# A change to a kernel

A Trainium2 kernel in raw Bass. Each change is traced through the code before it is run; then its result is given, and at the end why.

## The inputs

The reference program's inputs, by name, type and shape:

~~~text
x: float32 [4, 512, 256]
ctx_1024: float32 [4, 1601, 256]
L0_attn_qkv_w: float32 [256, 768]
L0_attn_qkv_b: float32 [768]
L0_attn_out_w: float32 [256, 256]
L0_attn_out_b: float32 [256]
L0_attn_g_attn: float32 [256]
L0_attn_b_attn: float32 [256]
L0_attn_g1: float32 [256]
L0_attn_b1: float32 [256]
L0_attn_g2: float32 [256]
L0_attn_b2: float32 [256]
L0_attn_w_ctx: float32 [256, 256]
L0_attn_w_x: float32 [256, 256]
L0_attn_b_inl: float32 [256]
L0_attn_ff_w1: float32 [256, 1024]
L0_attn_ff_b1: float32 [1024]
L0_attn_ff_w2: float32 [1024, 256]
L0_attn_ff_b2: float32 [256]
L0_xattn_Wq: float32 [256, 512]
L0_xattn_Wk: float32 [256, 512]
L0_xattn_Wv: float32 [256, 512]
L0_xattn_Wo: float32 [512, 256]
L0_xattn_bo: float32 [256]
L0_ffn_packed_weight: int32 [16384]
L0_ffn_weight_scale: float32 [1]
L0_ffn_bias: float32 [256]
L1_attn_W_dq: float32 [256, 64]
L1_attn_W_uq: float32 [64, 256]
L1_attn_W_dkv: float32 [256, 64]
L1_attn_W_uk: float32 [64, 256]
L1_attn_W_uv: float32 [64, 256]
L1_attn_W_o: float32 [256, 256]
L1_xattn_Uq: float32 [256, 128]
L1_xattn_Vq: float32 [256, 128]
L1_xattn_bq: float32 [256]
L1_xattn_Uk: float32 [256, 128]
L1_xattn_Vk: float32 [256, 128]
L1_xattn_bk: float32 [256]
L1_xattn_Uv: float32 [256, 128]
L1_xattn_Vv: float32 [256, 128]
L1_xattn_bv: float32 [256]
L1_xattn_Uo: float32 [256, 128]
L1_xattn_Vo: float32 [256, 128]
L1_xattn_bo: float32 [256]
L1_ffn_Wg: float32 [256, 6]
L1_ffn_bg: float32 [6]
L1_ffn_W1: float32 [6, 256, 512]
L1_ffn_b1: float32 [6, 512]
L1_ffn_W2: float32 [6, 512, 256]
L1_ffn_b2: float32 [6, 256]
L2_attn_log_A_real: float32 [64]
L2_attn_A_imag: float32 [64]
L2_attn_B: float32 [64, 256]
L2_attn_C: float32 [256, 64, 2]
L2_attn_D: float32 [256]
L2_attn_log_step: float32 [1]
L2_xattn_W: float32 [256, 512]
L2_xattn_b: float32 [256]
L2_ffn_base_W: float32 [256, 256]
L2_ffn_base_b: float32 [256]
L2_ffn_disc_mu: float32 [8, 256]
L2_ffn_disc_sigma: float32 [8, 256]
L2_ffn_down_W: float32 [8, 256, 64]
L2_ffn_down_b: float32 [8, 64]
L2_ffn_up_W: float32 [8, 64, 256]
L2_ffn_up_b: float32 [8, 256]
L2_ffn_conv_W: float32 [8, 256, 256]
L2_ffn_conv_b: float32 [8, 256]
L3_attn_qkv_w: float32 [256, 768]
L3_attn_qkv_b: float32 [768]
L3_attn_rq_w: float32 [256, 64]
L3_attn_rq_b: float32 [64]
L3_attn_rkv_w: float32 [256, 128]
L3_attn_rkv_b: float32 [128]
L3_attn_rout_w: float32 [64, 256]
L3_attn_rout_b: float32 [256]
L3_attn_out_w: float32 [256, 256]
L3_attn_out_b: float32 [256]
L3_attn_gl_w: float32 [16, 1]
L3_attn_gr_w: float32 [16, 1]
L3_xattn_Wq: float32 [256, 256]
L3_xattn_bq: float32 [256]
L3_xattn_Wk: float32 [256, 256]
L3_xattn_bk: float32 [256]
L3_xattn_Wv: float32 [256, 256]
L3_xattn_bv: float32 [256]
L3_xattn_Wo: float32 [256, 256]
L3_xattn_bo: float32 [256]
L3_ffn_w1: float32 [256, 1024]
L3_ffn_b1: float32 [1024]
L3_ffn_w2: float32 [1024, 256]
L3_ffn_b2: float32 [256]
~~~

## The kernel

This version passes the check below. Parts that the changes do not touch are left out, as marked.

~~~python
from contextlib import ExitStack, contextmanager
from dataclasses import dataclass, replace
import concourse.bass as bass
from concourse import mybir
F32 = mybir.dt.float32
BF16 = mybir.dt.bfloat16
I32 = mybir.dt.int32
ALU = mybir.AluOpType
ACT = mybir.ActivationFunctionType
AX = mybir.AxisListType
P = 128
B, S, D = 4, 512, 256
M = 1601
TT = S // P
# ... lines 15 to 26 left out
def stage(nc, *signals):
    with ExitStack() as held:
        last, used[:] = used[:], []
        turn = 1 - last[0][0] if last else 0
        sems = [held.enter_context(nc.semaphore(f"{s}_{turn}")) for s in signals]
        with nc.Block() as block:
            @block.sync
            def _(sp):
                for _turn, old, _held in last:
                    for s in old:
                        sp.sem_clear(s)
            yield (block, *sems)
        for _turn, _old, old_held in last:
            old_held.close()
        used.append((turn, sems, held.pop_all()))
# ... lines 42 to 70 left out
class Core:
    def __init__(self, nc, ctx):
# ... lines 73 to 82 left out
        sb16 = lambda name, shape: ctx.enter_context(nc.sbuf_tensor(name, shape, BF16))
# ... lines 84 to 99 left out
def constants_stage(core, x):
    nc = core.nc
    with ExitStack() as held:
        causal = held.enter_context(nc.sbuf_tensor(core.named("causal"), [P, 2, P], F32))
        with stage(nc, "filled", "x_loaded") as (block, filled, x_loaded):
# ... lines 105 to 120 left out
            def _(sp):
                for b in range(B):
                    sp.dma_start(core.x_all[:, b], x[b].rearrange("(t p) d -> p t d", p=P)).then_inc(x_loaded, 16)
                sp.wait_ge(x_loaded, 16 * B)
def load_stage(core, loads, zeroed=(), ones=()):
    nc = core.nc
    with stage(nc, "padding_zeroed", "loaded_by_sp", "loaded_by_act") as (block, padding_zeroed, by_sp, by_act):
# ... lines 128 to 136 left out
        def _(sp):
            if zeroed or ones:
                sp.wait_ge(padding_zeroed, len(zeroed) + len(ones))
            with nc.allow_non_contiguous_dma("biases and small tables, a value per partition"):
                for to, of in loads[0::2]:
                    sp.dma_start(to, of).then_inc(by_sp, 16)
            sp.wait_ge(by_sp, 16 * len(loads[0::2]))
# ... lines 144 to 215 left out
def norm_stage(core, source, out, add=None, total=None):
# ... lines 217 to 249 left out
def residual_norm(core, b, delta=None):
    delta = core.delta if delta is None else delta
    norm_stage(core, core.x[:], lambda t: core.x_all[:, bass.ds(b, 1), t].rearrange("p o d -> p (o d)"), add=delta[:], total=delta[:])
def out_of_bank(core, engine, to, scale=None, bias=None, func=None):
# ... lines 254 to 272 left out
def turned(core, source, to, rows=S, scale=None, bias=None, features=DT):
# ... lines 274 to 289 left out
def turned_back(core, source, evacuations, features=DT):
# ... lines 291 to 299 left out
def columns_out(core, weight, xT, to, n, m=P, bias=None, func=None, engines=("act", "dve")):
# ... lines 301 to 313 left out
def rows_out(core, xT, weight, n, cols, evacuation, bias_row=None):
    nc = core.nc
    jobs = []
    for t in range((n + P - 1) // P):
# ... lines 318 to 323 left out
        jobs.append(Job(multiply, *evacuation(t, r)))
# ... lines 325 to 343 left out
PARTS = 3
HEADS = 16
@dataclass
class Heads:
    k_parts: object
    q_parts: object
    v: object
    out: object
    heads: int
    at_once: int
    dh: int
    keys: int
    scale: float
    blocks: object
    valid: object = None
    lag: float = 1.9
    top: int = 0
def parts_stage(core, jobs):
    nc = core.nc
    pieces = [(x, parts, min(P, scratch.shape[1]), t) for x, parts, scratch in jobs for t in range(x.shape[1])]
    scratches = [scratch for x, _, scratch in jobs for _t in range(x.shape[1])]
    with stage(nc, "high_ready", "rest_ready", "middle_ready", "low_ready", "parts_stored") as (
            block, high_ready, rest_ready, middle_ready, low_ready, parts_stored):
        @block.scalar
# ... lines 368 to 388 left out
        def _(sp):
            for i, (x, parts, r, t) in enumerate(pieces):
                scratch = scratches[i]
                for part, ready in ((HIGH, high_ready), (MIDDLE, middle_ready), (LOW, low_ready)):
                    sp.wait_ge(ready, i + 1)
                    sp.dma_start(scratch[part, t * P:t * P + r], parts[0:r, part, t]).then_inc(parts_stored, 16)
            sp.wait_ge(parts_stored, 16 * PARTS * len(pieces))
def scratch_for(core, name, rows, n):
    return core.nc.dram_tensor(core.named(name), (PARTS, rows, n), BF16, kind="Internal").ap()
def load_batches(heads):
    cuts = [c for c in (0, 2, 6) if c < heads] + [heads]
    return [(x, y) for x, y in zip(cuts, cuts[1:]) if y > x]
def stacked_loads(engine, a, g, to, parts_of, side, semaphores):
    heads_of = parts_of.rearrange("c (h d) n -> c h d n", d=a.dh)
    for (h0, h1), loaded in zip(load_batches(a.at_once), semaphores):
        for term, rows in enumerate(STACKS[a.dh]):
            for r, parts in enumerate(rows):
                of = heads_of[parts[side], bass.ds(g * a.at_once + h0, h1 - h0)].rearrange("h d n -> d h n")
                engine.dma_start(to[r * a.dh:(r + 1) * a.dh, term, h0:h1], of).then_inc(loaded, 16)
def batch_loads(a):
    return 16 * sum(len(rows) for rows in STACKS[a.dh])
def value_slot(dh):
    return 32 if dh < 32 else dh
def copy_values(pool, a, g, vg, copied):
    KT = (a.keys + P - 1) // P
    full = KT if kt_rows(a.keys, KT - 1) == P else KT - 1
# ... lines 415 to 417 left out
    if full < KT:
        r = kt_rows(a.keys, KT - 1)
        pool.tensor_copy(vg[0:r, full], a.v[0:r, full, here]).then_inc(copied, 1)
def value_pieces(a):
    KT = (a.keys + P - 1) // P
    ragged = kt_rows(a.keys, KT - 1) < P
    return (1 if KT > 1 or not ragged else 0) + (1 if ragged else 0)
def attention_stage(core, a, g, bufs):
# ... lines 426 to 428 left out
    KT = (a.keys + P - 1) // P
# ... lines 430 to 432 left out
    qs, ks, og = bufs.qs, bufs.ks, bufs.og
# ... lines 434 to 439 left out
    for q in range(TT):
        bl = a.blocks(q)
        k0, k1 = bl[0][0] * P, min(a.keys, (bl[-1][0] + 1) * P)
        for i, c in enumerate(range(k0, k1, CHUNK)):
            head_chunks.append((q, i, c, min(CHUNK, k1 - c), [(kt, m) for kt, m, _ in bl if m is not None and c <= kt * P < c + CHUNK]))
            chunks_of_tile = max(chunks_of_tile, i + 1)
    CH = len(head_chunks)
    blocks = []
    for kt in range(KT):
        seen = [q for q in range(TT) if any(b[0] == kt for b in a.blocks(q))]
        masks = [(q, next(b[2] for b in a.blocks(q) if b[0] == kt)) for q in seen]
        blocks.append((kt, kt_rows(a.keys, kt), seen[0], len(seen), [(q, m) for q, m in masks if m is not None]))
    BL = len(blocks)
    first_block = [min(i for i, bl in enumerate(blocks) if bl[2] <= q < bl[2] + bl[3]) for q in range(TT)]
    last_block = [max(i for i, bl in enumerate(blocks) if bl[2] <= q < bl[2] + bl[3]) for q in range(TT)]
    order = sorted([(h + (i + 0.5) / CH, 0, h, i) for h in range(HB) for i in range(CH)] +
                   [(h + a.lag + (i + 0.5) / BL, 1, h, i) for h in range(HB) for i in range(BL)])
    plan = []
    turned, behind, outputs = 0, [], []
    for _, stream, h, i in order:
        if stream == 0:
            plan.append(("scores", h, i))
            if turned < h and i >= min(2, CH - 1):
                plan.append(("negative", turned, 0))
                turned += 1
        else:
            while turned <= h:
                plan.append(("negative", turned, 0))
                turned += 1
            plan.append(("shifted", h, i))
            if behind:
                plan.append(("values",) + behind[0])
                if outputs and behind[0][1] == 1 % BL:
                    plan.append(("output", outputs.pop(0), 0))
                if behind[0][1] == BL - 1:
                    outputs.append(behind[0][0])
            behind = [(h, i)]
    plan.append(("values",) + behind[0])
# ... lines 478 to 498 stand in the diff
            def split_maxima(h):
                pool.wait_ge(negative_copied, h + 1)
                if h >= 2:
                    pool.wait_ge(largest_loaded[h % 2], 16 * PARTS * (h // 2))
# ... lines 503 to 507 left out
            def sum_up(h, i):
                e = BL * h + i
                rows = blocks[i][1]
                sums, block_held = bufs.sums[:, h % 2], bufs.ring[:, e % RING]
                pool.wait_ge(exp_ready, e + 1)
                if i == 0:
                    if h >= 2:
                        pool.wait_ge(output_turned, h - 1)
                    pool.tensor_copy(sums, block_held).then_inc(summed, 1)
                else:
                    pool.wait_ge(summed, e)
                    pool.tensor_tensor(sums[0:rows], sums[0:rows], block_held[0:rows], ALU.add).then_inc(summed, 1)
            for what, h, i in plan:
                if what == "negative":
                    split_maxima(h)
                elif what == "values" and not side_by_side:
                    sum_up(h, i)
        @block.tensor
        def _(pe):
            def scores(h, i):
# ... lines 528 to 534 stand in the diff
                for o in range(0, w, BANK):
                    m = min(BANK, w - o)
                    inside = [(kt, mask) for kt, mask in masks if c + o <= kt * P < c + o + m]
                    out = core.psum[:, base + o:base + o + m]
                    for t in range(len(TERMS)):
                        last = nc.tensor.matmul(out, qs[0:stacked, t, h, q * P:(q + 1) * P], ks[0:stacked, t, h, c + o:c + o + m],
                                                start=(t == 0), stop=(t == len(TERMS) - 1 and not inside))
                    for j, (kt, mask) in enumerate(inside):
                        at = base + kt * P - c
                        last = nc.tensor.matmul(core.psum[:, at:at + kt_rows(a.keys, kt)], core.ident16[:], mask,
                                                start=False, stop=(j == len(inside) - 1))
                last.then_inc(scores_ready, 1)
            def shifted(h, i):
                e = BL * h + i
                kt, rows, q0, nq, masks = blocks[i]
                if i == 0:
                    pe.wait_ge(largest_loaded[h % 2], 16 * PARTS * (h // 2 + 1))
                if e >= 2:
                    pe.wait_ge(exp_ready, e - 1)
# ... lines 554 to 560 left out
                last.then_inc(shifted_ready, 1)
            def values(h, i):
                e = BL * h + i
                kt, rows, q0, nq, _ = blocks[i]
                pe.wait_ge(exp_ready, e + 1)
                if e == 0 and a.at_once < a.heads:
                    pe.wait_ge(v_copied, value_pieces(a))
                if i == 0 and h >= 1:
                    pe.wait_ge(output_copied, h)
# ... lines 570 to 574 left out
                else:
                    for half in range(2):
                        last = nc.tensor.matmul(core.bank(6)[half * dh:(half + 1) * dh, 0:HALF], vg[0:rows, kt, h],
                                                bufs.ring[0:rows, e % RING, half * HALF:(half + 1) * HALF],
                                                start=(i == 0), stop=(i == BL - 1))
                last.then_inc(values_added, 1)
            last_in_bank_7 = None
            for what, h, i in plan:
# ... lines 583 to 586 left out
                elif what == "values":
                    values(h, i)
                else:
                    if last_in_bank_7:
                        pe.wait_ge(*last_in_bank_7)
                    if what == "negative":
                        pe.wait_ge(negative_ready, h + 1)
                        nc.tensor.transpose(core.bank(7)[0:TT, 0:P], bufs.largest[:, h % 2], core.ident[:]).then_inc(negative_turned, 1)
                        last_in_bank_7 = (negative_copied, h + 1)
                    else:
                        pe.wait_ge(output_copied, h + 1)
                        if side_by_side:
                            last = nc.tensor.transpose(core.bank(7)[:, 0:P], bufs.output[:, 0:P], core.ident[:])
                        else:
                            pe.wait_ge(summed, BL * (h + 1))
                            for at in range(0, HALF, P):
                                nc.tensor.transpose(core.bank(7)[:, at:at + P], bufs.output[:, at:at + P], core.ident[:])
                            for q in range(TT):
                                last = nc.tensor.matmul(core.bank(7)[:, TT * dh + q:TT * dh + q + 1], bufs.sums[:, h % 2, q * P:(q + 1) * P],
                                                        core.ones[:, 0:1], start=True, stop=True)
                        last.then_inc(output_turned, 1)
# ... lines 608 to 614 stand in the diff
                    _, rows, _, nq, _ = blocks[i]
                    act.wait_ge(shifted_ready, e + 1)
                    if e >= RING:
                        act.wait_ge(values_added, e - RING + 1)
                        if not side_by_side:
                            act.wait_ge(summed, e - RING + 1)
                    nc.scalar.activation(bufs.ring[0:rows, e % RING, 0:nq * P], core.bank(4 + e % 2)[0:rows, 0:nq * P], ACT.Exp,
                                         scale=a.scale).then_inc(exp_ready, 1)
                elif what == "values" and i == BL - 1:
                    act.wait_ge(values_added, BL * (h + 1))
                    if h >= 1:
                        act.wait_ge(output_turned, h)
                    if side_by_side:
                        nc.scalar.copy(bufs.output[:, 0:P], core.bank(6)[:, 0:P]).then_inc(output_copied, 1)
                    else:
                        nc.scalar.copy(bufs.output[:], core.bank(6)[:, 0:HALF]).then_inc(output_copied, 1)
        @block.vector
        def _(dve):
            step = stepper(dve, dve_step)
            v = nc.vector
            for what, h, i in plan:
                if what == "scores":
                    n = CH * h + i
                    q, place, _, w, _ = head_chunks[i]
                    dve.wait_ge(scores_ready, n + 1)
                    base = (n % 2) * CHUNK
                    v.reduce_max(bufs.maxima[:, h % 2, q, place:place + 1], core.psum[:, base:base + w], AX.X).then_inc(maximum_taken, 1)
                    if i == CH - 1:
                        dve.wait_ge(maximum_taken, CH * (h + 1))
                        if h >= 2:
                            dve.wait_ge(negative_turned, h - 1)
                        v.tensor_reduce(bufs.largest[:, h % 2], bufs.maxima[:, h % 2, :, 0:chunks_of_tile], AX.X, ALU.max,
                                        negate=True).then_inc(negative_ready, 1)
# ... lines 648 to 652 left out
                elif what == "output":
                    dve.wait_ge(output_turned, h + 1)
# ... lines 655 to 658 left out
                    if not side_by_side:
# ... lines 660 to 664 left out
                        last.then_inc(out_kept, 1)
                    else:
                        v.tensor_tensor(og[:, :, h * dh:(h + 1) * dh], held[:, :, 0:dh],
                                        bufs.share[:].unsqueeze(2).to_broadcast([P, TT, dh]), ALU.mult).then_inc(out_kept, 1)
            if a.at_once < a.heads:
                dve.wait_ge(out_kept, HB)
# ... lines 671 to 687 left out
def attention_buffers(core, ctx, a):
    nc = core.nc
    KT = (a.keys + P - 1) // P
# ... lines 691 to 694 left out
    behind = stacked + PARTS <= P
    rows = stacked + PARTS if behind else P
    bufs = Buffers(qs=sb("qs", [rows, len(TERMS), HB, S], BF16), ks=sb("ks", [rows, len(TERMS), HB, a.keys], BF16),
                   ring=sb("ring", [P, 4, S]), output=sb("output", [P, P if dh < 32 else S // 2]),
                   maxima=sb("maxima", [P, 2, TT, 2]), largest=sb("largest", [P, 2, TT]), negative=sb("negative", [TT, 2, P]),
                   max_parts=sb("max_parts", [TT, 2, PARTS, P], BF16), share=sb("share", [P, TT]))
# ... lines 701 to 723 left out
def attention(core, a, bufs=None):
# ... lines 725 to 764 left out
    count = 20
    width = (keys + count - 1) // count
    return [(i, min(width, keys - i)) for i in range(0, keys, width)]
def top_attention_stage(core, a, bufs, exact_tile=None):
# ... lines 769 to 774 left out
    KT = (M_ + P - 1) // P
# ... lines 776 to 792 left out
    SLOTS = bufs.ks.shape[2] // GROUP
    query_batches = [(x, y) for x, y in ((0, GROUP), (GROUP, HB)) if y > x]
    with stage(nc, *[f"keys_{i}_loaded" for i in range(SLOTS)], "first_queries_loaded", "queries_loaded", "v_copied", "scores_ready", "scores_copied",
               "maximum_ready", "edge_ready", "edge_exp_ready", "low_ready", "exp_ready", "below_ready", "below_taken", "counted",
               "probs_ready", "checked", "probs_turned", "turned_copied", "values_ready", "output_copied", "output_turned", "out_kept",
               "segment_step", "round_step", "last_ready", "bound_ready", "dve_step") as (block, *sems):
        keys_loaded, queries_loaded = sems[:SLOTS], sems[SLOTS:SLOTS + 2]
        (v_copied, scores_ready, scores_copied, maximum_ready, edge_ready, edge_exp_ready, low_ready, exp_ready,
         below_ready, below_taken, counted, probs_ready, checked, probs_turned, turned_copied, values_ready, output_copied,
         output_turned, out_kept, segment_step, round_step, last_ready, bound_ready, dve_step) = sems[SLOTS + 2:]
        @block.sync
        def _(sp):
            keys_of = a.k_parts.rearrange("c (h d) n -> c d h n", d=dh)
            for i, h in enumerate(range(0, HB, GROUP)):
                if i >= SLOTS:
                    sp.wait_ge(scores_ready, NT * (h - (SLOTS - 1) * GROUP))
                at = (i % SLOTS) * GROUP
                here = bass.ds(exact_tile[0], 1) if exact else slice(h, h + GROUP)
                for r, parts in enumerate(stack):
                    sp.dma_start(bufs.ks[r * dh:(r + 1) * dh, 0, at:at + GROUP], keys_of[parts[0], :, here]).then_inc(keys_loaded[i % SLOTS], 16)
        @block.gpsimd
        def _(pool):
            if exact:
                full = M_ // P
                here = bass.ds(exact_tile[0], 1)
                pool.tensor_copy(vg[:, 0:full], a.v[:, 0:full, here]).then_inc(v_copied, 1)
                pool.tensor_copy(vg[0:M_ - full * P, full], a.v[0:M_ - full * P, full, here]).then_inc(v_copied, 1)
# ... lines 820 to 836 left out
        def _(pe):
            def scores(n):
                h, q = tiles[n]
                group = h // GROUP
                if q == 0 and h % GROUP == 0:
                    pe.wait_ge(keys_loaded[group % SLOTS], 16 * len(stack) * (group // SLOTS + 1))
                    if group < 2:
                        pe.wait_ge(queries_loaded[group], 16 * len(stack))
                if n >= 1:
                    pe.wait_ge(scores_copied if exact else exp_ready, n)
# ... lines 847 to 850 left out
                last.then_inc(scores_ready, 1)
# ... lines 852 to 862 left out
            def values(n):
                h, q = tiles[n]
                pe.wait_ge(turned_copied, TC * (n + 1))
                if n == 0 and exact:
                    pe.wait_ge(v_copied, 2)
                if q == 0 and h >= 1:
                    pe.wait_ge(output_copied, h)
# ... lines 870 to 874 left out
            def turn_output(h):
                pe.wait_ge(output_copied, h + 1)
                if h >= 1:
                    pe.wait_ge(out_kept, h)
                nc.tensor.transpose(core.bank(7)[:, 0:OUT], bufs.output[0:OUT], core.ident[0:OUT, 0:OUT]).then_inc(output_turned, 1)
# ... lines 880 to 890 left out
        def _(act):
            queries_of = a.q_parts.rearrange("c (h d) n -> c d h n", d=dh)
            for (h0, h1), loaded in zip(query_batches, queries_loaded):
                here = bass.ds(exact_tile[0], 1) if exact else slice(h0, h1)
                tokens = bass.ds(exact_tile[1] * P, P) if exact else slice(0, S)
                for r, parts in enumerate(stack):
                    act.dma_start(bufs.qs[r * dh:(r + 1) * dh, 0, h0:h1, 0:NT * P], queries_of[parts[1], :, here, tokens]).then_inc(loaded, 16)
# ... lines 898 to 907 left out
            def count_below(n):
                act.wait_ge(edge_ready, n + 1)
                act.wait_ge(exp_ready, n + 1)
# ... lines 911 to 926 left out
            for n in range(N + LAG + 1):
                if n < N:
                    if exact:
                        act.wait_ge(scores_ready, n + 1)
# ... lines 931 to 935 left out
                    nc.scalar.activation(bufs.exps[:, n % EXPS], bufs.below[:] if exact else scores_held, ACT.Exp, scale=a.scale,
                                         bias=bufs.negmax[:, n % 2:n % 2 + 1]).then_inc(exp_ready, 1)
# ... lines 938 to 943 left out
                if n >= LAG + 1 and (n - LAG) % NT == 0:
                    h = (n - LAG) // NT - 1
                    act.wait_ge(values_ready, NT * (h + 1))
                    if h >= 1:
                        act.wait_ge(output_turned, h)
                    nc.scalar.copy(bufs.output[0:OUT], core.bank(6)[0:OUT, 0:P]).then_inc(output_copied, 1)
        @block.vector
        def _(dve):
            step = stepper(dve, dve_step)
            v = nc.vector
            def take_maximum(n, best):
                if n >= 2:
                    dve.wait_ge(exp_ready if exact else edge_exp_ready, n - 1)
                v.tensor_scalar(bufs.negmax[:, n % 2:n % 2 + 1], best, -a.scale, None, ALU.mult).then_inc(maximum_ready, 1)
            def all_taken():
# ... lines 959 to 967 left out
                dve.wait_ge(exp_ready, 1)
                v.scalar_tensor_tensor(out=bufs.probs[:], in0=bufs.probs[:], scalar=TAKEN / 2, in1=bufs.exps[:, 0],
                                       op0=ALU.is_lt, op1=ALU.mult).then_inc(probs_ready, 1)
            def segment(n, i):
                if i == 0:
                    if n >= 2:
                        dve.wait_ge(edge_ready, n - 1)
                    dve.wait_ge(scores_ready, n + 1)
# ... lines 976 to 1019 left out
            def keep_output(h):
                dve.wait_ge(output_turned, h + 1)
                held = core.bank(7)[:, 0:OUT].rearrange("p (t s) -> p t s", s=slot)
                step(v.reciprocal(bufs.share[:, 0:NT], held[:, :, dh]))
                v.tensor_tensor(og[:, 0:NT, h * dh:(h + 1) * dh], held[:, :, 0:dh],
                                bufs.share[:, 0:NT].unsqueeze(2).to_broadcast([P, NT, dh]), ALU.mult).then_inc(out_kept, 1)
# ... lines 1026 to 1043 left out
            dve.wait_ge(out_kept, HB)
# ... lines 1045 to 1053 left out
def top_flag_stage(core, bufs):
    nc = core.nc
    n = bufs.wrong.shape[1]
    with stage(nc, "summed", "flag_ready") as (block, summed, flag_ready):
        @block.tensor
        def _(pe):
            nc.tensor.matmul(core.bank(0)[0:1, 0:n], core.ones[:, 0:1], bufs.wrong[:], start=True, stop=True).then_inc(summed, 1)
        @block.vector
        def _(dve):
            dve.wait_ge(summed, 1)
            nc.vector.tensor_copy(bufs.flags[:], core.bank(0)[0:1, 0:n]).then_inc(flag_ready, 1)
            dve.wait_ge(flag_ready, 1)
def top_attention(core, a):
    nc = core.nc
    KT = (a.keys + P - 1) // P
# ... lines 1069 to 1072 left out
    with ExitStack() as ctx:
        sb = lambda name, shape, dt=F32: ctx.enter_context(nc.sbuf_tensor(core.named(name), shape, dt))
        bufs = TopBuffers(
            qs=sb("qs", [stacked, 1, H, S], BF16), ks=sb("ks", [stacked, 1, 6, a.keys], BF16), vg=sb("vg", [P, KT, 1, value_slot(dh)]),
# ... lines 1077 to 1083 left out
        with stage(nc, "filled") as (block, filled):
            @block.vector
            def _(dve):
                for j in range(BEST):
                    nc.vector.memset(bufs.wanted[:, j:j + 1], a.keys - 2.0 * (a.top - (j + 1))).then_inc(filled, 1)
# ... lines 1089 to 1102 left out
        to = v[0:r, t, :, 0:dh]
# ... lines 1104 to 1115 left out
        parts_stage(core, [(self.x[k], self.parts[k], scratch[k]) for k in scratch])
def all_blocks(keys):
    return lambda q: [(kt, None, None) for kt in range((keys + P - 1) // P)]
def causal_blocks(core):
    return lambda q: [(kt, None, None) for kt in range(q)] + [(q, core.causal16[:], core.causalT16[:])]
def inputs_stage(core, b, ctx_in, rows, ctxT):
# ... lines 1122 to 1124 left out
    with stage(nc, *[f"context_{i}_loaded" for i in range(len(chunks))], "taken_by_dve", "taken_by_act", "turned_ready",
               "copied_by_act", "copied_by_dve") as (block, *sems):
        context_loaded = sems[:len(chunks)]
        taken_by_dve, taken_by_act, turned_ready, copied_by_act, copied_by_dve = sems[len(chunks):]
# ... lines 1129 to 1133 left out
        def _(sp):
            here = ctx_in[bass.ds(b, 1)]
            for (t, n, r), loaded in zip(chunks, context_loaded):
                if r == P:
                    sp.dma_start(rows[:, t:t + n], here[:, t * P:(t + n) * P].rearrange("o (t p) d -> p (o t) d", p=P)).then_inc(loaded, 16)
                else:
                    assert n == 1
                    sp.dma_start(rows[0:r, t], here[:, t * P:t * P + r].rearrange("o p d -> p (o d)")).then_inc(loaded, 16)
# ... lines 1142 to 1175 left out
def context_load(core, ctx_in, b, rows):
    nc = core.nc
    full = M // P
    with stage(nc, "context_loaded") as (block, context_loaded):
        @block.sync
        def _(sp):
            here = ctx_in[bass.ds(b, 1)]
            sp.dma_start(rows[:, 0:full], here[:, 0:full * P].rearrange("o (t p) d -> p (o t) d", p=P)).then_inc(context_loaded, 16)
            sp.dma_start(rows[0:M - full * P, full], here[:, full * P:M].rearrange("o p d -> p (o d)")).then_inc(context_loaded, 16)
            sp.wait_ge(context_loaded, 32)
def matrix(w, p=P):
    return w.rearrange("(k p) n -> p k n", p=p)
def l0_attn(core, w):
# ... lines 1189 to 1191 left out
    with ExitStack() as ctx:
# ... lines 1193 to 1201 left out
        v = sb("v", [P, TT, HEADS, value_slot(D // HEADS)])
        q_parts, k_parts = scratch_for(core, "q_parts", D, S), scratch_for(core, "k_parts", D, S)
# ... lines 1204 to 1209 left out
            (ff1[:], matrix(w["L0_attn_ff_w1"])), (ff1_b[:], columned(w["L0_attn_ff_b1"])),
            (ff2[:], matrix(w["L0_attn_ff_w2"])), (ff2_b[:], rowed(w["L0_attn_ff_b2"])),
        ], zeroed=[v[:]], ones=[v[:, :, :, 16]])
        y = sb("y", [P, TT, D])
        o, oT = sb("o", [P, TT, D]), sb("oT", [P, DT, S])
        attnT, drive = sb("attnT", [P, DT, S]), sb("drive", [P, DT, S])
        state, speed, rest, u = (sb(n, [P, DT, S]) for n in ("state", "speed", "rest", "u"))
        hT = sb("hT", [P, FF // P, S])
        heads = Heads(k_parts, q_parts, v, o, HEADS, HEADS, 16, S, 0.25, causal_blocks(core), lag=4.0)
        heads_buffers = attention_buffers(core, ctx, heads)
        with loop(nc, B) as b:
            take_stage(core, b)
            norm_stage(core, core.x[:], lambda t: y[:, t])
            product_stage(core, turned(core, y, core.xT, scale=gains["g_attn"], bias=gains["b_attn"]))
            with ExitStack() as early:
                split = Split(core, early, q=(DT, S), k=(DT, S))
# ... lines 1226 to 1228 left out
                split.store(core, q=q_parts, k=k_parts)
            attention(core, heads, heads_buffers)
# ... lines 1231 to 1238 left out
            with stage(nc, "rest_ready") as (block, rest_ready):
# ... lines 1240 to 1251 left out
def recurrence_stage(core, w_x, drive, state, speed, rest, u, step_size, steps):
# ... lines 1253 to 1256 left out
    with stage(nc, "products_ready", "summed", "tanh_ready", "speed_ready", "state_ready", "damped", "rest_ready") as (
# ... lines 1258 to 1268 left out
        def _(dve):
# ... lines 1270 to 1279 left out
            for i, cut in enumerate(turns):
# ... lines 1281 to 1283 left out
                v.tensor_tensor(u[:, :, cut], core.bank(i % CHUNKS)[:, 0:DT * W].rearrange("p (f n) -> p f n", n=W),
                                drive[:, :, cut], ALU.add).then_inc(summed, 1)
            update(len(turns) - 1)
        @block.scalar
        def _(act):
            for i in range(len(turns) + 1):
                if i < len(turns):
                    cut = turns[i]
                    act.wait_ge(summed, i + 1)
# ... lines 1293 to 1303 left out
def l0_xattn(core, w, ctx_in):
    nc = core.nc
    INNER = w["L0_xattn_Wq"].shape[1]
    with ExitStack() as ctx:
# ... lines 1308 to 1310 left out
        q_parts, k_parts = scratch_for(core, "q_parts", INNER, S), scratch_for(core, "k_parts", INNER, M)
# ... lines 1312 to 1381 left out
def l1_attn(core, w):
    nc = core.nc
    C = w["L1_attn_W_dq"].shape[1]
    with ExitStack() as ctx:
# ... lines 1386 to 1388 left out
        v = sb("v", [P, TT, HEADS, value_slot(D // HEADS)])
        q_parts, k_parts = scratch_for(core, "q_parts", D, S), scratch_for(core, "k_parts", D, S)
        wo = sb("wo", [P, DT, D])
        load_stage(core, [
            (w_dq[:], matrix(w["L1_attn_W_dq"])), (w_dkv[:], matrix(w["L1_attn_W_dkv"])),
            (w_uq[:], matrix(w["L1_attn_W_uq"], C)), (w_uk[:], matrix(w["L1_attn_W_uk"], C)),
            (w_uv[:], matrix(w["L1_attn_W_uv"], C)), (wo[:], matrix(w["L1_attn_W_o"])),
        ], zeroed=[v[:]], ones=[v[:, :, :, 16]])
        cqT, ckvT = sb("cqT", [C, 1, S]), sb("ckvT", [C, 1, S])
        o, oT = sb("o", [P, TT, D]), sb("oT", [P, DT, S])
        heads = Heads(k_parts, q_parts, v, o, HEADS, HEADS, 16, S, 0.25, causal_blocks(core), lag=4.0)
        heads_buffers = attention_buffers(core, ctx, heads)
        with loop(nc, B) as b:
            take_turned_stage(core, b)
            product_stage(core, [*columns_out(core, w_dq, core.xT, cqT, S, m=C), *columns_out(core, w_dkv, core.xT, ckvT, S, m=C)])
            with ExitStack() as early:
                split = Split(core, early, q=(DT, S), k=(DT, S))
                product_stage(core, [*columns_out(core, w_uq, cqT, split.x["q"], S), *columns_out(core, w_uk, ckvT, split.x["k"], S),
                                     *rows_out(core, ckvT, w_uv, S, D, values_into(core, v, 16))])
                split.store(core, q=q_parts, k=k_parts)
            attention(core, heads, heads_buffers)
# ... lines 1410 to 1412 left out
def l1_xattn(core, w, ctx_in):
# ... lines 1414 to 1416 left out
    with ExitStack() as ctx:
# ... lines 1418 to 1421 left out
        v, o = sb("v", [P, MT, HEADS, value_slot(16)]), sb("o", [P, TT, D])
# ... lines 1423 to 1436 left out
        q_parts, k_parts = scratch_for(core, "q_parts", D, S), scratch_for(core, "k_parts", D, M)
# ... lines 1438 to 1463 left out
def l1_ffn(core, w):
    nc = core.nc
    E, _, H = w["L1_ffn_W1"].shape
# ... lines 1467 to 1511 left out
def experts_stage(core, w1, b1, w2, b2, mix, mixT, hT):
    nc = core.nc
    E, HT = w1.shape[1], hT.shape[2]
    with stage(nc, "hidden_products", "hidden_ready", "out_products", "summed") as (
            block, hidden_products, hidden_ready, out_products, summed):
        @block.tensor
        def _(pe):
# ... lines 1519 to 1526 left out
            def output(e):
                pe.wait_ge(hidden_ready, HT * (e + 1))
                for t in range(TT):
                    pe.wait_ge(summed, TT * e + t + 1)
# ... lines 1531 to 1546 left out
        def _(dve):
            for t in range(TT):
                dve.wait_ge(out_products, t + 1)
                nc.vector.tensor_copy(core.delta[:, t], core.bank(4 + t)[:, 0:D]).then_inc(summed, 1)
            for e in range(E):
                for t in range(TT):
                    dve.wait_ge(out_products, TT * (e + 1) + t + 1)
                    dve.wait_ge(summed, TT * e + t + 1)
                    nc.vector.scalar_tensor_tensor(out=core.delta[:, t], in0=core.bank(4 + t)[:, 0:D], scalar=mix[:, t, e:e + 1],
                                                   in1=core.delta[:, t], op0=ALU.mult, op1=ALU.add).then_inc(summed, 1)
# ... lines 1557 to 1717 left out
    E, _, R = w["L2_ffn_down_W"].shape
# ... lines 1719 to 1808 left out
def l3_attn(core, w):
    nc = core.nc
    L, CH, HD = 64, S // 64, 16
    with ExitStack() as ctx:
# ... lines 1813 to 1817 left out
        v, rvr = sb("v", [P, TT, HEADS, value_slot(HD)]), sb("rvr", [L, 1, L // HD, value_slot(HD)])
        q_parts, k_parts = scratch_for(core, "q_parts", D, S), scratch_for(core, "k_parts", D, S)
        rq_parts, rk_parts = scratch_for(core, "rq_parts", L, S), scratch_for(core, "rk_parts", L, L)
# ... lines 1821 to 1823 left out
        some_key, some_chunk = sb("some_key", [P, TT]), sb("some_chunk", [P, TT])
        sb16 = lambda name, shape: ctx.enter_context(nc.sbuf_tensor(core.named(name), shape, BF16))
        before16, after16, chunks16 = sb16("before16", [P, P]), sb16("after16", [P, P]), sb16("chunks16", [P, TT, L])
        beforeT16, afterT16, chunksT16 = sb16("beforeT16", [P, P]), sb16("afterT16", [P, P]), sb16("chunksT16", [L, TT, P])
        qkv, qkv_b = w["L3_attn_qkv_w"], w["L3_attn_qkv_b"]
        load_stage(core, [
            (wq[:], matrix(qkv[:, 0:D])), (wk[:], matrix(qkv[:, D:2 * D])), (wv[:], matrix(qkv[:, 2 * D:3 * D])),
            (bq[:], columned(qkv_b[0:D])), (bk[:], columned(qkv_b[D:2 * D])), (bv[:], rowed(qkv_b[2 * D:3 * D])),
            (rq[:], matrix(w["L3_attn_rq_w"])), (rk[:], matrix(w["L3_attn_rkv_w"][:, 0:L])), (rv[:], matrix(w["L3_attn_rkv_w"][:, L:2 * L])),
            (rbq[:], columned(w["L3_attn_rq_b"], L)), (rbk[:], columned(w["L3_attn_rkv_b"][0:L], L)), (rbv[:], rowed(w["L3_attn_rkv_b"][L:2 * L])),
            (rout[:], matrix(w["L3_attn_rout_w"], L)), (rout_b[:], rowed(w["L3_attn_rout_b"])),
            (wo[:], matrix(w["L3_attn_out_w"])), (bo[:], rowed(w["L3_attn_out_b"])),
            (gl[:], spread_over(w["L3_attn_gl_w"].rearrange("a b -> (a b)"))), (gr[:], spread_over(w["L3_attn_gr_w"].rearrange("a b -> (a b)"))),
        ], zeroed=[v[:], rvr[:]], ones=[v[:, :, :, HD], rvr[:, :, :, HD]])
        with ExitStack() as early:
            eb = lambda name, shape: early.enter_context(nc.sbuf_tensor(core.named(name), shape, F32))
            square, chunks, chunksT = eb("square", [P, 4, P]), eb("chunks", [P, TT, L]), eb("chunksT", [L, TT, P])
            with stage(nc, "filled") as (block, filled):
                @block.gpsimd
                def _(pool):
                    for t, value in ((some_key, 1.0), (some_chunk, 1.0), (square, 0.0), (chunks, 0.0), (chunksT, 0.0)):
# ... lines 1845 to 1850 left out
                    for q in range(TT):
                        pool.affine_select(out=chunks[:, q], in_=chunks[:, q], compare_op=ALU.is_ge, fill=MASKED, base=q * P - CH, pattern=[[-CH, L]], channel_multiplier=1).then_inc(filled, 1)
                        pool.affine_select(out=chunksT[:, q], in_=chunksT[:, q], compare_op=ALU.is_ge, fill=MASKED, base=q * P - CH, pattern=[[1, P]], channel_multiplier=-CH).then_inc(filled, 1)
                    pool.affine_select(out=some_key[:, 0:1], in_=some_key[:, 0:1], compare_op=ALU.is_gt, fill=0.0, base=0, pattern=[[0, 1]], channel_multiplier=1).then_inc(filled, 1)
                    pool.affine_select(out=some_chunk[:, 0:1], in_=some_chunk[:, 0:1], compare_op=ALU.is_ge, fill=0.0, base=-CH, pattern=[[0, 1]], channel_multiplier=1).then_inc(filled, 1)
                    pool.wait_ge(filled, 11 + 2 * TT)
                    for to, of in ((before16, square[:, 0]), (after16, square[:, 1]), (beforeT16, square[:, 2]), (afterT16, square[:, 3]),
                                   (chunks16, chunks[:]), (chunksT16, chunksT[:])):
                        pool.tensor_copy(to[:], of).then_inc(filled, 1)
                    pool.wait_ge(filled, 17 + 2 * TT)
        def local_blocks(q):
            return ([(q - 1, after16[:], afterT16[:])] if q else []) + [(q, before16[:], beforeT16[:])]
        o, oT, pooledT = sb("o", [P, TT, D]), sb("oT", [P, DT, S]), sb("pooledT", [P, DT, L])
        lat, latT, remote = sb("lat", [P, TT, L]), sb("latT", [L, 1, S]), sb("remote", [P, TT, D])
        gated, gate, gate2 = sb("gated", [P, TT * 16, HD]), sb("gate", [P, TT * 16]), sb("gate2", [P, TT * 16])
        local = Heads(k_parts, q_parts, v, o, HEADS, HEADS, HD, S, 0.25, local_blocks, valid=some_key, lag=4.0)
        local_buffers = attention_buffers(core, ctx, local)
        remote_heads = Heads(rk_parts, rq_parts, rvr, lat, L // HD, 4, HD, L, 0.25, lambda q: [(0, chunks16[:, q], chunksT16[:, q])], valid=some_chunk, lag=4.0)
        remote_heads_buffers = attention_buffers(core, ctx, remote_heads)
        with loop(nc, B) as b:
            take_turned_stage(core, b)
            with stage(nc, "dve_step") as (block, dve_step):
                @block.vector
                def _(dve):
                    step = stepper(dve, dve_step)
                    for k in range(DT):
                        step(nc.vector.reduce_sum(pooledT[:, k], core.xT[:, k].rearrange("p (l c) -> p l c", c=CH), AX.X))
                    step(nc.vector.tensor_scalar(pooledT[:], pooledT[:], 1.0 / CH, None, ALU.mult))
            with ExitStack() as early:
                split = Split(core, early, q=(DT, S), k=(DT, S), rq=(1, S), rk=(1, L))
                product_stage(core, [
                    *columns_out(core, wq, core.xT, split.x["q"], S, bias=bq), *columns_out(core, wk, core.xT, split.x["k"], S, bias=bk),
                    *rows_out(core, core.xT, wv, S, D, values_into(core, v, HD), bias_row=bv[:]),
                    *columns_out(core, rq, core.xT, split.x["rq"], S, m=L, bias=rbq), *columns_out(core, rk, pooledT, split.x["rk"], L, m=L, bias=rbk),
                    *rows_out(core, pooledT, rv, L, L, values_into(core, rvr, HD), bias_row=rbv[:])])
                split.store(core, q=q_parts, k=k_parts, rq=rq_parts, rk=rk_parts)
            attention(core, local, local_buffers)
            attention(core, remote_heads, remote_heads_buffers)
            def turn_lat(bank):
                for t in range(TT):
                    last = nc.tensor.transpose(bank[0:L, t * P:(t + 1) * P], lat[:, t], core.ident[:])
# ... lines 1892 to 1894 left out
            with stage(nc, "dve_step", "logit_ready", "gate_ready") as (block, dve_step, logit_ready, gate_ready):
                by_head = lambda t: t[:].rearrange("p t (h s) -> p (t h) s", s=HD)
                wide = lambda t: t[:].unsqueeze(1).to_broadcast([P, TT * 16, HD])
                @block.vector
                def _(dve):
                    v_ = nc.vector
                    step = stepper(dve, dve_step)
# ... lines 1902 to 1917 left out
def l3_xattn(core, w, ctx_in):
    nc = core.nc
    with ExitStack() as ctx:
# ... lines 1921 to 1925 left out
        q_parts, k_parts = scratch_for(core, "q_parts", D, S), scratch_for(core, "k_parts", D, M)
# ... lines 1927 to 1932 left out
        heads = Heads(k_parts, q_parts, v, o, HEADS, HEADS, 16, M, 0.25, all_blocks(M))
# ... lines 1934 to 1963 left out
def decoder(nc, w, out, layers=range(12)):
    with ExitStack() as ctx:
        core = Core(nc, ctx)
# ... lines 1967 to 1975 left out
        with stage(nc, "stored") as (block, stored):
            @block.sync
            def _(sp):
                for b in range(B):
                    sp.dma_start(out[b].rearrange("(t p) d -> p t d", p=P), core.x_all[:, b]).then_inc(stored, 16)
                sp.wait_ge(stored, 16 * B)
# ... lines 1982 to 1995 left out
~~~

## The check

Each version is built for the chip and then run in the instruction-level simulator with its race detector on. The run must end, and the outputs must be finite and agree with the reference within bounds. A version can fail by a data race, a semaphore race, a deadlock, NaN or inf, wrong values, a read of memory that it has not written, or a refusal by the build. The simulator fills memory that was never written with NaN and refuses most reads of bytes that still belong to an earlier tile. The race detector takes semaphore waits and drains, with what follows from them, as order. Queue order serves between TensorE's matmuls and transposes, except in the row-tile case below; on another engine it does not order a compute instruction's write after an earlier compute instruction's read, whatever the distance. It also counts as data races, when nothing orders them, two engines on one PSUM bank and 32-partition quadrant, reads included; two matmuls from different row tiles of one tiling mode into one bank and quadrant; and two Pool instructions in which different Q7 cores both read or both write the same 16 partitions, the cores being counted from each operand's start partition. A wait on an engine's compute instruction covers its earlier compute instructions. Most reads of SBUF or PSUM bytes last written under another tensor's name are refused, padding included.

## Change 1, to the kernel above

~~~diff
--- before.py
+++ after.py
@@ -478,21 +478,22 @@
     outputs.append(behind[0][0])
     plan += [("output", h, 0) for h in outputs]
     batches = load_batches(HB)
-    with stage(nc, *[f"operands_{i}_loaded" for i in range(len(batches))], "v_copied", "scores_ready", "maximum_taken", "negative_ready",
+    with stage(nc, *[f"{operand}_{i}_loaded" for operand in ("keys", "queries") for i in range(len(batches))], "v_copied", "scores_ready", "maximum_taken", "negative_ready",
                "negative_turned", "negative_copied", "gp_step", "parts_ready", "largest_loaded_even", "largest_loaded_odd", "shifted_ready", "exp_ready", "values_added",
                "output_copied", "output_turned", "out_kept", "summed", "dve_step") as (block, *sems):
-        loaded = sems[:len(batches)]
+        keys_loaded, queries_loaded = sems[:len(batches)], sems[len(batches):2 * len(batches)]
         (v_copied, scores_ready, maximum_taken, negative_ready, negative_turned, negative_copied, gp_step, parts_ready,
-         *largest_loaded, shifted_ready, exp_ready, values_added, output_copied, output_turned, out_kept, summed, dve_step) = sems[len(batches):]
+         *largest_loaded, shifted_ready, exp_ready, values_added, output_copied, output_turned, out_kept, summed, dve_step) = sems[2 * len(batches):]
         @block.sync
         def _(sp):
-            stacked_loads(sp, a, g, ks, a.k_parts, 0, loaded)
+            stacked_loads(sp, a, g, ks, a.k_parts, 0, keys_loaded)
             for h in range(HB):
                 sp.wait_ge(parts_ready, h + 1)
                 for part in range(PARTS):
                     sp.dma_start(bufs.largest_row(part, h), bufs.max_parts[:, h % 2, part]).then_inc(largest_loaded[h % 2], 16)
         @block.gpsimd
         def _(pool):
+            stacked_loads(pool, a, g, qs, a.q_parts, 1, queries_loaded)
             if a.at_once < a.heads:
                 copy_values(pool, a, g, vg, v_copied)
             step = stepper(pool, gp_step)
@@ -528,7 +529,9 @@
                 n = CH * h + i
                 q, _, c, w, masks = head_chunks[i]
                 if i == 0 and h in [b[0] for b in batches]:
-                    pe.wait_ge(loaded[[b[0] for b in batches].index(h)], 2 * batch_loads(a))
+                    batch = [b[0] for b in batches].index(h)
+                    pe.wait_ge(keys_loaded[batch], batch_loads(a))
+                    pe.wait_ge(queries_loaded[batch], batch_loads(a))
                 if n >= 2:
                     pe.wait_ge(maximum_taken, n - 1)
                 base = (n % 2) * CHUNK
@@ -608,7 +611,6 @@
                         last_in_bank_7 = (out_kept, h + 1)
         @block.scalar
         def _(act):
-            stacked_loads(act, a, g, qs, a.q_parts, 1, loaded)
             for what, h, i in plan:
                 if what == "shifted":
                     e = BL * h + i
~~~

### Trace

1. The diff, hunk by hunk.
 - Semaphore list: `operands_{i}_loaded` becomes `keys_{i}_loaded` and `queries_{i}_loaded`, and the two slices and the offset of the unpacking change.
 - SP: key loads count on `keys_loaded`.
 - Pool: gains `stacked_loads(pool, a, g, qs, a.q_parts, 1, queries_loaded)` as its first work. This writes `bufs.qs`.
 - PE `scores`: one wait for `2 * batch_loads(a)` becomes two waits for `batch_loads(a)`.
 - ACT: loses its query loads.

2. Does the slicing still give each name its own semaphore? For `at_once` 16, `load_batches(16)` has cuts 0, 2, 6, 16, so three batches: (0,2), (2,6), (6,16). The comprehension runs `operand` outermost, giving keys_0..2 and then queries_0..2. `sems[:3]` is the keys, `sems[3:6]` the queries, and `sems[6:]` starts at `v_copied`. From `v_copied` to `dve_step` there are 18 names. The unpacking has 8 before the star and 8 after it, so `*largest_loaded` receives two, even and odd. For `at_once` 4 the batches are (0,2) and (2,4), the slices are 2 and 2, and the rest starts at 4. The names line up.

3. Do the semaphores fit? The stage now takes 6 + 18 = 24, three more than before. `stage` keeps the previous stage's set until the present block ends, so two such stages would hold 48. The Trainium skill gives 256 per NeuronCore. `top_attention_stage` also uses `keys_{i}_loaded`, but the suffix `_{turn}` alternates, so neighbouring stages differ in name, just as `v_copied` and `scores_ready` already occur in both.

4. Do the counts match the waits? In `stacked_loads` each batch has, per term, one DMA per entry of `rows`, each adding 16. That is 16 times the sum of `len(rows)`, which is `batch_loads(a)`. Formerly keys and queries together made twice that on one semaphore. Each semaphore now has one operand's full count, and PE waits for exactly that. No partial total can satisfy the wait, because reaching it requires all 16 increments of every DMA in the batch. The lines of `STACKS` are left out, but both sides use the same table.

5. Does PE wait before every read? `scores(h, i)` reads `qs[0:stacked, t, h, ...]` and `ks[..., h, ...]`.
 - h = 0, i = 0: batch 0, waits on keys 0 and queries 0, covering heads 0 and 1.
 - h = 1: not a batch start; it reads slices already covered.
 - h = 2: batch 1, covering heads 2 to 5.
 - h = 6: batch 2, covering 6 to 15, so head 15 is covered by a wait PE passed earlier.
 Scores appear in the plan by head in increasing order, since their key is h + (i + 0.5)/CH. The exact reads in `shifted` are left out, but shifted work for head h sorts after that head's scores by `lag`, and it is on PE as well.

6. Did the removed ACT line carry any wait or order? `stacked_loads` contains only `dma_start` with an increment. ACT's first use is `act.wait_ge(shifted_ready, e + 1)` before it reads bank 4 + e % 2, and it never reads `qs`. What goes from ACT is issue work alone.

7. Is the new Pool DMA legal? Source and destination are both BF16: `scratch_for` makes BF16 DRAM tensors and `qs` is BF16, so no cast arises. The Trainium skill ties only transposes to SP and ACT; the rearrange here moves `h` and `d` while `n` stays innermost, so it is an ordinary copy with 1024-byte runs of 512 elements. The destination `to[r * dh:(r + 1) * dh, term, h0:h1]` takes partitions from dim 0 and remains inside the row. PSUM is not involved.

8. Could descriptors overflow Pool's ring? The Trainium skill warns of too many descriptors for the 16 KiB carveout. With dh = 16 and the last batch of 10 heads, one DMA has 16 × 10 = 160 runs per side. All 16 heads make 256 runs per stacked part. Rings of 16 partitions hold 16 × 16384 / 16 = 16384 descriptors per side. Even six parts would make 1536 runs plus completions. The row count per term is unseen, but it has a ceiling: `stacked` cannot exceed 128 partitions. No printed number comes near the ring's size.

9. Does the runtime index work on Pool? `bass.ds(g * a.at_once + h0, h1 - h0)` uses `g`. `copy_values(pool, a, g, ...)` already receives `g` on Pool when `at_once < heads`, though its `here` line is left out. The same expression is built on SP and ACT in the earlier version. The definition of the loop is unseen.

10. Are the DMA's accesses ordered against neighbouring writers and readers? `q_parts` is written in `parts_stage`, which ends with SP waiting for `16 * PARTS * len(pieces)` before the next block. Inside the stage, SP's writes of `largest_row` follow `parts_ready`, which comes through the maxima from `scores_ready`, after both PE waits for that head's batch. Could a largest row lie in `qs` and meet a later batch's load? `rows = stacked + PARTS` puts extra rows behind the stacked ones, while Pool loads write only stacked rows. The exact body of `largest_row` is left out; the heads would differ too, since the loads name `h0:h1`.

11. Can the new Pool work stall the loop? The query DMAs precede `copy_values` and `split_maxima`, and contain no wait. `split_maxima(0)` waits for `negative_copied`, whose chain begins with PE's scores, which need loads already issued. No circle forms. `copy_values` writes `vg`, not `qs`, so it shares no bytes with the DMAs.

12. Is clearing safe? The next stage's SP block clears every semaphore in `sems`, including the new ones. PE waits at 0, 2 and 6 for the full value of all six, so no increment is outstanding when the block finishes.

13. Weighing. The riskiest new access is Pool's DMA into `qs` against PE's matmul reads; `pe.wait_ge(queries_loaded[batch], batch_loads(a))` closes it with the full count. What remains is the unseen builder treatment of Pool-issued DMAs with a runtime index. No fault follows from the printed lines, so the forecast is that the version will pass.

Verdict before the run: it passes the check (chance of passing: 87 in 100).

### Result

The version failed with a semaphore race.

~~~text
SemaphoreRace: Pool (I-2001) drains, which waits for semaphore $130 queries_0_loaded_1 to reach 192, the software DGE's count for the DMAs it queued on it, but the semaphore is at 96 after being decremented or cleared without a dma_reset: on hardware Pool is still waiting (dma_reset the semaphore before clearing it).
~~~

## Trying a fix

The message says that Pool's drain waits for 192 on `queries_0_loaded_1`, while the semaphore holds 96. One stage adds `batch_loads(a)` to it, and 96 is six DMAs of 16. The next block's SP runs `sp.sem_clear(s)`, which takes the value to 0 but leaves Pool's software count at 96. When the same semaphore serves a later turn-1 attention stage, six more DMAs take the count to 192 and the value only to 96. The added Pool `stacked_loads` line set this off; the former loads came from SP and ACT. A repair can drop Pool's count before every clear, after the loads have landed and PE has passed its waits. The end of the Pool work in the same stage serves any later clear, likely the left-out ones in `loop` too, and leaves `stage` unchanged. No other printed Pool DMA shows the slip.

~~~diff
--- before.py
+++ after.py
@@ -524,4 +524,8 @@
                 elif what == "values" and not side_by_side:
                     sum_up(h, i)
+            pool.wait_ge(scores_ready, CH * HB)
+            for s in queries_loaded:
+                pool.wait_ge(s, batch_loads(a))
+                pool.dma_reset(range(s.num, s.num + 1))
         @block.tensor
         def _(pe):
~~~

PE's last score comes after all its waits on the query semaphores, so Pool resets only counts whose DMAs have landed and whose waiters are through. SP clears them in a later block, and the next use starts both count and value at zero. The new waits close no circle, since PE's scores do not depend on them. The main risk is the unseen handling of `dma_reset` with a range of one semaphore number, and whether a clear on SP after it is accepted. Chance of passing: 68 in 100.

The patched version passed the check.

The patched version passed, so `dma_reset` within the stage, before a later clear, cures the fault; that version was not run on a chip. The loads stay on Pool and the change is kept whole. `pool.wait_ge(scores_ready, CH * HB)` adds little order, since `split_maxima(HB - 1)` already waits on a chain that follows the last score; no run tested it alone. That `loop` clears too was a guess at left-out lines.

## Why change 1 failed

The deciding rule comes from the message: the software DGE keeps its own count of the DMAs queued on a semaphore, and a clear without a `dma_reset` leaves that count standing. The Trainium skill says that a DMA issued from Pool is SWDGE. Before the change the `sem_clear` lines were harmless, because these loads were HWDGE, issued from SP and ACT. The message says that on hardware Pool would still be waiting, which is harm on a chip.

The trace in hindsight. Step 12 went wrong. It said that the "SP block clears every semaphore in `sems`, including the new ones" and closed because "no increment is outstanding when the block finishes". The total had indeed arrived; the missing check was whether a bare clear suits a semaphore that now counts software-generated DMAs. Outstanding increments were taken to be the only hazard. The patched version keeps that clear and puts the reset before it.

The printed lines pointed there: `sp.sem_clear(s)`, the new `pool` argument, the loop over `B`, and the lack of any other printed Pool `dma_start`. Step 7 judged Pool's DMA by dtype, transpose, layout and PSUM but not by how its semaphore is recycled, and step 11 found no wait added on Pool, missing the drain. Step 13 carried the gap on: it took the DMA's access to `qs` for the main risk, called it closed, and forecast a pass.

Step 10 was loose as well: it read `rows` as `stacked + PARTS` only, though the code takes `P` when that does not fit. The message does not bear on that. The counts in steps 2, 3 and 4 hold.

To carry over. When DMA issue moves from SP or ACT to Pool, check how the semaphore it increments is recycled: per the message, a semaphore with software-DGE DMAs queued on it needs `dma_reset` before it is decremented or cleared.
